# A change to a kernel

A Trainium2 kernel in Tile for eight cores. Each change is traced through the code before it is run; then its result is given, and at the end why.

## The inputs

From the reference program:

~~~python
kernel_name = 'mk_prb_d1_jaxref_r8_2254c7'
~~~

The reference program's inputs, by name, type and shape, before any split over the cores:

~~~text
L0_attn_x: bfloat16 [2, 1024, 512]
L0_attn_wq_a: bfloat16 [192, 512]
L0_attn_q_norm_w: bfloat16 [192]
L0_attn_wq_b: bfloat16 [6144, 192]
L0_attn_wkv_a: bfloat16 [128, 512]
L0_attn_kv_norm_w: bfloat16 [64]
L0_attn_wkv_b: bfloat16 [8192, 64]
L0_attn_wo: bfloat16 [512, 4096]
L0_ffn_w12: bfloat16 [1024, 512]
L0_ffn_b12: bfloat16 [1024]
L0_ffn_w3: bfloat16 [512, 512]
L0_ffn_b3: bfloat16 [512]
~~~

## The kernel

This version passes the check below.

~~~python
from collections import deque
import numpy as np
import ml_dtypes
import concourse.bass as bass
from concourse import mybir
BF = mybir.dt.bfloat16
F16 = mybir.dt.float16
F32 = mybir.dt.float32
AF = mybir.ActivationFunctionType
ALU = mybir.AluOpType
ET = mybir.EngineType
G8 = [list(range(8))]
C8 = ("core_a", "core_b", "hbm")
def input_shard_spec():
    return {
        "L0_attn_x": ("core_a", None, None),
        "L0_attn_wq_b": (C8, None),
        "L0_attn_wkv_b": (C8, None),
        "L0_attn_wo": (None, C8),
        "L0_ffn_w12": (C8, None),
        "L0_ffn_w3": (C8, None),
    }
def _tables():
    bf = ml_dtypes.bfloat16
    ident = np.eye(128, dtype=np.float32)
    perm = np.zeros((128, 128), np.float32)
    for hh in range(2):
        for i in range(32):
            for two in range(2):
                perm[hh * 64 + 2 * i + two, hh * 64 + two * 32 + i] = 1
    swap = np.zeros((128, 128), np.float32)
    swap[np.arange(128) ^ 32, np.arange(128)] = 1
    const = np.concatenate([ident, perm, swap], axis=1).astype(bf)
    freqs = (1.0 / 10000.0 ** (np.arange(0, 64, 2, dtype=np.float32) / np.float32(64))).astype(np.float32)
    tabk = np.zeros((4, 128, 128), np.float32)
    tabq = np.zeros((4, 128, 512), np.float32)
    mask = np.zeros((4, 128, 128), np.float32)
    p = np.arange(128)
    for j in range(4):
        tok = 4 * np.arange(256) + j
        ang = (tok[None, :].astype(np.float32) * freqs[p % 32][:, None]).astype(np.float32)
        sign = np.where((p % 64) < 32, -1.0, 1.0)[:, None]
        tabq[j, :, 0:256] = np.cos(ang)
        tabq[j, :, 256:512] = np.sin(ang) * sign
        for i in range(2):
            t = (512 * i + 4 * p + j)[:, None].astype(np.float32)
            a = (t * freqs[None, :]).astype(np.float32)
            tabk[j, :, 32 * i:32 * i + 32] = np.cos(a)
            tabk[j, :, 64 + 32 * i:96 + 32 * i] = np.sin(a)
        key = 4 * (p % 32) + p // 32
        ok = (key[:, None] <= (4 * np.arange(32) + j)[None, :]).astype(np.float32)
        mask[j] = np.tile(ok, (1, 4))
    col = np.arange(1024)
    tok = 128 * (col // 128) + 4 * (col % 32) + (col % 128) // 32
    thr = np.zeros((4, 128, 32), np.float32)
    for j in range(4):
        thr[j] = 128 * (np.arange(32) % 8)[None, :] + (4 * (p % 32) + j)[:, None]
    return const, tabk, tabq.astype(np.float16), mask.astype(bf), tok.astype(np.float32)[None, :], thr
def kernel(tc, ins, outs):
    nc = tc.nc
    out = outs[0]
    x = ins["L0_attn_x"]
    const_np, tabk_np, tabq_np, mask_np, tok_np, thr_np = _tables()
    const_d = nc.inline_tensor(const_np, name="const_tab")
    tabk_d = nc.inline_tensor(tabk_np, name="ropek_tab")
    tabq_d = nc.inline_tensor(tabq_np, name="ropeq_tab")
    tok_d = nc.inline_tensor(tok_np, name="tok_tab")
    thr_d = nc.inline_tensor(thr_np, name="thr_tab")
    mask_d = nc.inline_tensor(mask_np, name="mask_tab")
    with (
        tc.sbuf_pool(name="sb", bufs=1) as sb,
        tc.sbuf_pool(name="wk", bufs=2) as wk,
        tc.sbuf_pool(name="pt", bufs=6) as pt,
        tc.psum_pool(name="ps", bufs=1) as ps,
    ):
        def S_tile(shape, dt, name):
            return ps.tile(shape, dt, tag="S", bufs=3, name=name)
        def M_tile(shape, dt, name):
            return ps.tile(shape, dt, tag="M", bufs=2, name=name)
        W1all = sb.tile([128, 2, 8, 512], BF, name="W1all")
        kall = sb.tile([128, 8, 256], BF, name="kall")
        fall = sb.tile([128, 8, 768], BF, name="fall")
        oall = sb.tile([128, 2, 8, 512], BF, name="oall")
        og = sb.tile([128, 8 * 1026], BF, name="og")
        ogr = sb.tile([128, 8, 1024], BF, name="redo_og")
        def row(ap):
            return ap.rearrange("j p f -> p (j f)")
        cst = sb.tile([128, 384], BF, name="cst")
        wqn = sb.tile([128, 4, 192], BF, name="wqn")
        wkvb = sb.tile([128, 8, 64], BF, name="wkvb")
        wqp = sb.tile([64, 4, 192], BF, name="wqp")
        wkva = sb.tile([128, 512], BF, name="wkva")
        wqa = sb.tile([96, 2, 512], BF, name="wqa")
        w12 = sb.tile([128, 512], BF, name="w12")
        w3 = sb.tile([64, 512], BF, name="w3")
        xq = sb.tile([128, 2, 512], BF, name="xq")
        tabk = sb.tile([128, 128], F32, name="tabk")
        tabq = sb.tile([128, 512], F16, name="tabq")
        mask = sb.tile([128, 128], BF, name="mask")
        wo = sb.tile([128, 4, 512], BF, name="wo")
        kvw = sb.tile([128, 64], BF, name="kvw")
        b3 = sb.tile([128, 512], BF, name="b3")
        qnw_b = sb.tile([96, 2], BF, name="qnw_b")
        b12_b = sb.tile([128, 8], BF, name="b12_b")
        wqb = ins["L0_attn_wq_b"].rearrange("(h d) k -> d h k", h=4)
        man = tc.manual_schedule(engines={ET.PE, ET.Activation, ET.DVE, ET.Pool, ET.SP})
        col = tc.collective(replica_groups=G8, shared_outs=[W1all[:], kall[:], fall[:], oall[:], og[:], ogr[:]], sems=10, stream="w")
        ident, perm_p, perm_s = cst[:, 0:128], cst[:, 128:256], cst[:, 256:384]
        epsq = sb.tile([128, 2], F32, name="epsq")
        wd = sb.tile([128, 512], BF, name="wd")
        Cv = sb.tile([128, 8, 65], BF, name="Cv")
        def rstd_of(dst, var, eps, mul, n):
            t = wk.tile([128, n], F32, tag="rs_t", name="rs_t")
            nc.scalar.activation(out=t[:], in_=var, func=AF.Ln, scale=mul, bias=epsq[:, eps:eps + 1])
            nc.scalar.activation(out=dst, in_=t[:], func=AF.Exp, scale=-0.5)
        with man, col as cc:
            j_sp = nc.sync.partition_id() % 4
            b_dve = nc.vector.partition_id() // 4
            nc.gpsimd.memset(wd[:], 0.0)
            nc.gpsimd.memset(epsq[:, 0:1], 1e-5)
            nc.gpsimd.memset(epsq[:, 1:2], 1e-6)
            nc.gpsimd.memset(Cv[:, :, 64:65], 1.0)
            xs = x[0].rearrange("(i p j) h -> p i j h", p=128, j=4)
            nc.scalar.dma_start(out=cst[:], in_=const_d[:, :])
            nc.scalar.dma_start(out=wkva[:], in_=ins["L0_attn_wkv_a"][:, :])
            nc.scalar.preload_act_table_set("natural_log_exp_and_others")
            for i in range(2):
                nc.sync.dma_start(out=xq[:, i:i + 1, :], in_=xs[:, i:i + 1, bass.ds(j_sp, 1), :].rearrange("p i j h -> p i (j h)"))
            nc.sync.dma_start(out=wqa[:], in_=ins["L0_attn_wq_a"].rearrange("(k p) h -> p k h", p=96))
            nc.sync.dma_start(out=wqn[:], in_=wqb[0:128])
            nc.sync.dma_start(out=wkvb[:], in_=ins["L0_attn_wkv_b"].rearrange("(h d) c -> d h c", d=128))
            nc.sync.dma_start(out=wqp[:], in_=wqb[128:192])
            nc.sync.dma_start(out=tabk[:], in_=row(tabk_d[bass.ds(j_sp, 1), :, :]))
            nc.sync.dma_start(out=kvw[:], in_=ins["L0_attn_kv_norm_w"].rearrange("(o c) -> o c", o=1).to_broadcast([128, 64]))
            nc.sync.dma_start(out=qnw_b[:], in_=ins["L0_attn_q_norm_w"].rearrange("(k p) -> p k", p=96))
            nc.sync.dma_start(out=wo[:], in_=ins["L0_attn_wo"].rearrange("(n p) d -> p n d", p=128))
            def loads_behind_w1():
                nc.gpsimd.memset(tabq[0:1, 0:1], 0.0)
                nc.sync.dma_start(out=tabq[:], in_=row(tabq_d[bass.ds(j_sp, 1), :, :]))
            def loads_behind_k():
                nc.gpsimd.memset(w12[0:1, 0:1], 0.0)
                nc.sync.dma_start(out=w12[:], in_=ins["L0_ffn_w12"][:, :])
                nc.sync.dma_start(out=w3[:], in_=ins["L0_ffn_w3"][:, :])
                nc.sync.dma_start(out=mask[:], in_=row(mask_d[bass.ds(j_sp, 1), :, :]))
                nc.sync.dma_start(out=b12_b[:], in_=ins["L0_ffn_b12"].rearrange("(r p) -> p r", p=128))
                nc.sync.dma_start(out=b3[:], in_=ins["L0_ffn_b3"].rearrange("(o c) -> o c", o=1).to_broadcast([128, 512]))
            s_w1, s_k, s_f, s_o, s_g = cc.sems[0:2], cc.sems[2], cc.sems[3], cc.sems[4:6], cc.sems[6:10]
            def send(dst, src, sem):
                inc = cc.remote_dma_broadcast_einops(dst, src, remote_sem=sem, repeat="R p f -> S p R f")
                cc.wait_inc(sem, inc, acquire=[dst])
            def bank(tag, shape, dt, name):
                return ps.tile(shape, dt, tag=tag, bufs=1, name=name)
            wps = bank("pv1", [128, 512], F32, "wps")
            def spin(n, w=512):
                for _ in range(n):
                    nc.tensor.matmul(wps[:, 0:w], wd[:, 0:128], wd[:, 0:w], start=True, stop=True)
            spin(3)
            wkvaT = sb.tile([128, 4, 128], BF, name="wkvaT")
            pst = S_tile([128, 4, 128], BF, "wkvaT_ps")
            for kc in range(4):
                nc.tensor.transpose(pst[:, kc, :], wkva[:, 128 * kc:128 * kc + 128], ident)
            nc.scalar.copy(out=wkvaT[:], in_=pst[:])
            spin(2)
            wqaT = sb.tile([128, 4, 192], BF, name="wqaT")
            pst = bank("acc", [128, 4, 192], BF, "wqaT_ps")
            for kc in range(4):
                for kh in range(2):
                    nc.tensor.transpose(pst[:, kc, 96 * kh:96 * kh + 96], wqa[:, kh, 128 * kc:128 * kc + 128], ident[0:96, 0:96])
            st = sb.tile([128, 2, 6], F32, name="st")
            mv = sb.tile([128, 2, 2], F32, name="mv")
            for i in range(2):
                nc.vector.bn_stats(out=st[:, i, :], in_=xq[:, i, :])
            for i in range(2):
                nc.vector.bn_aggr(out=mv[:, i, :], in_=st[:, i, :])
            rs = sb.tile([128, 2], F32, name="rs")
            rstd_of(rs[:], mv[:, :, 1], 0, 1.0, 2)
            nc.scalar.copy(out=wqaT[:], in_=pst[:])
            xn = sb.tile([128, 2, 512], BF, name="xn")
            for i in range(2):
                nc.vector.tensor_scalar(out=xn[:, i, :], in0=xq[:, i, :], scalar1=mv[:, i, 0:1], scalar2=rs[:, i:i + 1],
                                        op0=ALU.subtract, op1=ALU.mult)
            spin(3)
            xT = sb.tile([128, 4, 256], BF, name="xT")
            for i in range(2):
                px = M_tile([128, 4, 128], BF, "xT_ps")
                for kc in range(4):
                    nc.tensor.transpose(px[:, kc, :], xn[:, i, 128 * kc:128 * kc + 128], ident)
                if i == 0:
                    nc.scalar.copy(out=xT[:, :, 0:128], in_=px[:])
                else:
                    nc.vector.tensor_copy(out=xT[:, :, 128:256], in_=px[:])
            W1 = sb.tile([96, 2, 2, 2, 128], BF, name="W1")
            qcps = S_tile([96, 2, 2, 2, 64], F32, "qc_ps")
            for p in range(2):
                for kh in range(2):
                    for hh in range(2):
                        h = 2 * p + hh
                        nc.tensor.matmul(qcps[:, p, kh, 1 - hh, :], wqn[:, h, 96 * kh:96 * kh + 96], wkvb[:, 2 * h, :],
                                         start=True, stop=True)
            nc.scalar.copy(out=W1[:, :, 0].rearrange("a p k c -> a p (k c)"), in_=qcps[:].rearrange("a p k h c -> a p (k h c)"))
            peps = S_tile([96, 2, 2, 2, 64], BF, "pe_ps")
            for h in range(4):
                for kh in range(2):
                    nc.tensor.transpose(peps[:, h // 2, kh, h % 2, :], wqp[:, h, 96 * kh:96 * kh + 96], perm_p[0:64, 0:64])
            nc.vector.tensor_copy(out=W1[:, 0, 1], in_=peps[:, 0].rearrange("a k h c -> a k (h c)"))
            def w1_send(p):
                send(W1all[0:96, p], W1[:, p].rearrange("a t k c -> a (t k c)"), s_w1[p])
            w1_send(0)
            loads_behind_w1()
            kvps = [bank(tag, [128, 2, 64], F32, "kv_ps") for tag in ("pv0", "acc")]
            for part in range(2):
                for i in range(2):
                    for kc in range(4):
                        nc.tensor.matmul(kvps[part][:, i, :], xT[:, kc, 128 * i:128 * i + 128], wkvaT[:, kc, 64 * part:64 * part + 64],
                                         start=kc == 0, stop=kc == 3)
            qaps = S_tile([128, 2, 192], F32, "qa_ps")
            for i in range(2):
                for kc in range(4):
                    nc.tensor.matmul(qaps[:, i, :], xT[:, kc, 128 * i:128 * i + 128], wqaT[:, kc, :], start=kc == 0, stop=kc == 3)
            ssq = sb.tile([128, 2], F32, name="kssq")
            junk = sb.tile([128, 192], F32, name="junk")
            for i in range(2):
                nc.scalar.activation(out=junk[:, 0:64], in_=kvps[0][:, i, :], func=AF.Square, accum_out=ssq[:, i:i + 1])
            kcat = sb.tile([128, 2, 128], BF, name="kcat")
            kpay = sb.tile([128, 256], BF, name="kpay")
            pe = kvps[1][:].rearrange("p i (f two) -> p two i f", two=2)
            rt = sb.tile([128, 2, 2, 2, 32], F32, name="rt")
            for t in range(2):
                tab = tabk[:, 64 * t:64 * t + 64].rearrange("p (i f) -> p i f", i=2)
                for two in range(2):
                    nc.vector.tensor_tensor(out=rt[:, t, two], in0=pe[:, two], in1=tab, op=ALU.mult)
            krs = sb.tile([128, 2], F32, name="krs")
            rstd_of(krs[:], ssq[:], 1, 1.0 / 64, 2)
            qssq = sb.tile([128, 2], F32, name="qssq")
            for i in range(2):
                nc.scalar.activation(out=junk[:], in_=qaps[:, i, :], func=AF.Square, accum_out=qssq[:, i:i + 1])
            qrs = sb.tile([128, 2], F32, name="qrs")
            rstd_of(qrs[:], qssq[:], 1, 1.0 / 192, 2)
            nc.vector.tensor_tensor(out=kcat[:, :, 0:32], in0=rt[:, 0, 0], in1=rt[:, 1, 1], op=ALU.subtract)
            nc.vector.tensor_tensor(out=kcat[:, :, 32:64], in0=rt[:, 1, 0], in1=rt[:, 0, 1], op=ALU.add)
            kTps = S_tile([128, 256], BF, "kT_ps")
            for i in range(2):
                nc.vector.scalar_tensor_tensor(out=kcat[:, i, 64:128], in0=kvps[0][:, i, :], scalar=krs[:, i:i + 1], in1=kvw[:],
                                               op0=ALU.mult, op1=ALU.mult)
            woT = sb.tile([128, 4, 512], BF, name="woT")
            wops = [bank(("pv1", "acc")[hp], [128, 2, 512], BF, "wo_ps") for hp in range(2)]
            def wo_trans(hp):
                for hh in range(2):
                    h = 2 * hp + hh
                    for nb in range(4):
                        nc.tensor.transpose(wops[hp][:, hh, 128 * nb:128 * nb + 128], wo[:, nb, 128 * h:128 * h + 128], ident)
            wo_trans(0)
            for i in range(2):
                nc.tensor.transpose(kTps[:, 128 * i:128 * i + 128], kcat[:, i, :], ident)
            qan = sb.tile([128, 2, 192], BF, name="qan")
            for i in range(2):
                nc.scalar.activation(out=qan[:, i, :], in_=qaps[:, i, :], func=AF.Copy, scale=qrs[:, i:i + 1])
            nc.scalar.preload_act_table_set("exp_and_others")
            nc.vector.tensor_copy(out=kpay[:], in_=kTps[:])
            send(kall[:], kpay[:], s_k)
            loads_behind_k()
            qnw = sb.tile([96, 2], F32, name="qnw")
            nc.vector.tensor_copy(out=qnw[:], in_=qnw_b[:])
            qaT = sb.tile([96, 2, 256], BF, name="qaT")
            qTps = [S_tile([96, 256], BF, f"qT_ps{kh}") for kh in range(2)]
            wo_trans(1)
            for kh in range(2):
                for i in range(2):
                    nc.tensor.transpose(qTps[kh][:, 128 * i:128 * i + 128], qan[:, i, 96 * kh:96 * kh + 96], ident)
                nc.vector.tensor_scalar(out=qaT[:, kh, :], in0=qTps[kh][:], scalar1=qnw[:, kh:kh + 1], scalar2=None, op0=ALU.mult)
            nc.vector.tensor_copy(out=W1[:, 1, 1], in_=peps[:, 1].rearrange("a k h c -> a k (h c)"))
            w1_send(1)
            nc.vector.tensor_copy(out=woT[:, 2:4, :], in_=wops[1][:])
            QA_all = sb.tile([128, 4, 8, 4, 32], BF, name="QA_all")
            QB_all = sb.tile([128, 4, 8, 4, 32], BF, name="QB_all")
            QAs = [QA_all[:, sp] for sp in range(4)]
            QBs = [QB_all[:, sp] for sp in range(4)]
            cosq = [tabq[:, 128 * tb:128 * tb + 128].unsqueeze(1).to_broadcast([128, 4, 128]) for tb in range(2)]
            sinq = [tabq[:, 256 + 128 * tb:384 + 128 * tb].unsqueeze(1).to_broadcast([128, 4, 128]) for tb in range(2)]
            def qp_mm(sp, tb, ty, alloc):
                p, u = sp // 2, sp % 2
                pq = alloc([128, 4, 128], F32, f"q{ty}_ps")
                for rr in range(4):
                    for kh in range(2):
                        nc.tensor.matmul(pq[:, rr, :], W1all[0:96, p, 4 * u + rr, ty * 256 + kh * 128:ty * 256 + kh * 128 + 128],
                                         qaT[:, kh, 128 * tb:128 * tb + 128], start=kh == 0, stop=kh == 1)
                return pq
            def qv(t, lo, tb):
                return t[lo:lo + 64, 4 * tb:4 * tb + 4].rearrange("p g h m -> p h g m")
            def sv(t, lo):
                return t[lo:lo + 64].rearrange("p h (g m) -> p h g m", m=32)
            def qc_evict(sp, tb, pqc):
                nc.scalar.copy(out=qv(QBs[sp], 0, tb), in_=sv(pqc, 0))
                nc.vector.tensor_copy(out=qv(QAs[sp], 64, tb), in_=sv(pqc, 64))
            def rope_cos(raw, tb, eng):
                t1 = wk.tile([128, 4, 128], BF, tag="t1", bufs=6, name="t1")
                eng.tensor_tensor(out=t1[:], in0=raw, in1=cosq[tb], op=ALU.mult)
                return t1
            def rope_sin(swp, tb):
                t2 = wk.tile([128, 4, 128], BF, tag="t2", name="t2")
                nc.vector.tensor_tensor(out=t2[:], in0=swp, in1=sinq[tb], op=ALU.mult)
                return t2
            def rope_add(sp, tb, t1, t2):
                nc.vector.tensor_tensor(out=qv(QAs[sp], 0, tb), in0=sv(t1, 0), in1=sv(t2, 0), op=ALU.add)
                nc.gpsimd.tensor_tensor(out=qv(QBs[sp], 64, tb), in0=sv(t1, 64), in1=sv(t2, 64), op=ALU.add)
                ready_q.add((tb, sp))
            def qproj_pe(sp, tb, pq=None):
                if pq is None:
                    pq = qp_mm(sp, tb, 1, E_tile)
                raw = wk.tile([128, 4, 128], BF, tag="raw", bufs=4, name="raw")
                if tb:
                    nc.scalar.copy(out=raw[:], in_=pq[:])
                else:
                    nc.vector.tensor_copy(out=raw[:], in_=pq[:])
                t1 = rope_cos(raw[:], tb, nc.gpsimd)
                swp = wk.tile([128, 4, 128], BF, tag="swp", bufs=4, name="swp")
                for a in range(4):
                    b = a ^ 1
                    nc.sync.dma_start(out=swp[32 * a:32 * a + 32], in_=raw[32 * b:32 * b + 32])
                push(0, lambda: rope_add(sp, tb, t1, rope_sin(swp[:], tb)), at=now[0] + (6 if now[0] < 8 else 12))
            def qproj_c(sp, tb, pq=None):
                qc_evict(sp, tb, pq or qp_mm(sp, tb, 0, E_tile))
            ready_q = set()
            fillers = deque()
            now = [0]
            def push(cost, fn, *args, at=0, ready=lambda: True, front=False):
                (fillers.appendleft if front else fillers.append)((at, cost, lambda: fn(*args), ready))
            def next_filler(step, credit):
                for f in fillers:
                    if f[0] <= step and (f[1] == 0 or credit > 0) and f[3]():
                        fillers.remove(f)
                        return f
                return None
            n_early = [0]
            def E_tile(shape, dt, name):
                n_early[0] += 1
                if n_early[0] % 3 == 0 and now[0] < 33:
                    return bank("acc", shape, dt, name)
                return M_tile(shape, dt, name)
            def send_o(p):
                send(oall[:, p], opay[:, p, :], s_o[p])
            KA = sb.tile([128, 8, 4, 32], BF, name="KA")
            KB = sb.tile([128, 8, 4, 32], BF, name="KB")
            def k_select(K, flip):
                for lo, hi in (((0, 128),) if not flip else ((0, 64), (64, 128))):
                    src = (lo + 64 * flip) % 128
                    nc.vector.tensor_copy(out=K[lo:hi].rearrange("p k j m -> p j k m"),
                                          in_=kall[src:src + hi - lo, bass.ds(b_dve * 4, 4), :].rearrange("p j (k m) -> p j k m", m=32))
            pqe = qp_mm(0, 1, 1, M_tile)
            pqc = qp_mm(0, 1, 0, S_tile)
            raw = wk.tile([128, 4, 128], BF, tag="raw", bufs=4, name="raw")
            nc.scalar.copy(out=raw[:], in_=pqe[:])
            sw = bank("pv0", [128, 4, 128], F32, "sw_ps")
            nc.tensor.matmul(sw[:], perm_s, raw[:].rearrange("p r f -> p (r f)"), start=True, stop=True)
            nc.scalar.copy(out=qv(QAs[0], 64, 1), in_=sv(pqc, 64))
            nc.scalar.copy(out=qv(QBs[0], 0, 1), in_=sv(pqc, 0))
            t1 = rope_cos(raw[:], 1, nc.vector)
            t2 = rope_sin(sw[:], 1)
            k_select(KA, 0)
            rope_add(0, 1, t1, t2)
            k_select(KB, 1)
            fpay = sb.tile([128, 768], BF, name="fpay")
            pq1 = [qp_mm(1, 1, 1, M_tile), qp_mm(1, 1, 0, M_tile)]
            pst = bank("pv0", [128, 768], BF, "f_ps")
            for kc in range(4):
                nc.tensor.transpose(pst[:, 128 * kc:128 * kc + 128], w12[:, 128 * kc:128 * kc + 128], ident)
            for mc in range(4):
                nc.tensor.transpose(pst[:, 512 + 64 * mc:576 + 64 * mc], w3[:, 128 * mc:128 * mc + 128], ident[0:64, 0:64])
            nc.vector.tensor_copy(out=fpay[:], in_=pst[:])
            send(fall[:], fpay[:], s_f)
            KAf = KA[:].rearrange("p k j m -> p k (j m)")
            KBf = KB[:].rearrange("p k j m -> p k (j m)")
            def values():
                cps = bank("acc", [128, 8, 64], BF, "c_ps")
                for k in range(8):
                    nc.tensor.transpose(cps[:, k, :], KBf[0:64, k, :], ident[0:64, 0:64])
                nc.vector.tensor_copy(out=Cv[:, :, 0:64], in_=cps[:])
            opay = sb.tile([128, 2, 512], BF, name="opay")
            def wo_absorb(p):
                pso = E_tile([128, 512], F32, "ov_ps")
                for hh in range(2):
                    h = 2 * p + hh
                    nc.tensor.matmul(pso[64 * hh:64 * hh + 64, :], wkvb[:, 2 * h + 1, :], woT[:, h, :], start=True, stop=True)
                nc.vector.tensor_copy(out=opay[:, p, :], in_=pso[:])
            def send_outs():
                for p in range(2):
                    send_o(p)
            b12 = sb.tile([128, 8], F32, name="b12")
            b12h = sb.tile([128, 8], F32, name="b12h")
            xb = sb.tile([128, 2, 512], F32, name="xb")
            x4 = sb.tile([128, 4, 256], BF, name="x4")
            osb = sb.tile([128, 1026], BF, name="osb")
            rall = sb.tile([128, 2, 8, 4], F32, name="rall")
            scale = 1.0 / float(np.sqrt(np.float32(192.0)))
            def bias_prep():
                nc.gpsimd.tensor_copy(out=b12[:], in_=b12_b[:])
                nc.gpsimd.tensor_scalar(out=b12h[:], in0=b12_b[:], scalar1=0.5, scalar2=None, op0=ALU.mult)
            def small_prep():
                for i in range(2):
                    nc.gpsimd.tensor_tensor(out=xb[:, i, :], in0=xq[:, i, :], in1=b3[:], op=ALU.add)
            def ffn1(m):
                pf = E_tile([128, 2, 256], F32, "f12_ps")
                for t in range(2):
                    for kc in range(4):
                        nc.tensor.matmul(pf[:, t, :], fall[:, 4 * t + m, 128 * kc:128 * kc + 128], xT[:, kc, :],
                                         start=kc == 0, stop=kc == 3)
                th = wk.tile([128, 256], F32, tag="th", bufs=4, name="th")
                a = wk.tile([128, 256], F32, tag="fa", name="fa")
                v = wk.tile([128, 256], F32, tag="fv", bufs=3, name="fv")
                nc.scalar.activation(out=th[:], in_=pf[:, 0, :], func=AF.Tanh, scale=0.5, bias=b12h[:, m:m + 1])
                nc.vector.tensor_scalar(out=a[:], in0=pf[:, 0, :], scalar1=b12[:, m:m + 1], scalar2=0.5, op0=ALU.add, op1=ALU.mult)
                nc.vector.scalar_tensor_tensor(out=v[:], in0=pf[:, 1, :], scalar=b12[:, 4 + m:5 + m], in1=a[:], op0=ALU.add, op1=ALU.mult)
                nc.gpsimd.tensor_tensor(out=th[:], in0=th[:], in1=v[:], op=ALU.mult)
                nc.gpsimd.tensor_tensor(out=x4[:, m, :], in0=th[:], in1=v[:], op=ALU.add)
            accs = {}
            def halves(tb):
                return [(0, 512)] if tb == 1 else [(0, 256), (256, 512)]
            parts = {}
            def accumulate(tb, lhs, rhs, only=None):
                if tb not in accs:
                    accs[tb] = [ps.tile([128, hi - lo], F32, tag=("acc", "M")[n], bufs=n + 1, name=f"acc{tb}{n}")
                                for n, (lo, hi) in enumerate(halves(tb))]
                for n, (lo, hi) in enumerate(halves(tb)):
                    if only in (None, n):
                        k = parts[tb, n] = parts.get((tb, n), 0) + 1
                        for c in range(4):
                            nc.tensor.matmul(accs[tb][n][:], lhs(c), rhs(c, lo, hi), start=k == 1 and c == 0,
                                             stop=k == 5 and c == 3, skip_group_check=True)
                        if k == 5:
                            push(0, ship, tb, n)
            def ffn2(tb):
                accumulate(tb, lambda c: x4[:, c, 128 * tb:128 * tb + 128],
                           lambda c, lo, hi: fall[:, lo // 64:hi // 64, 512 + 64 * c:576 + 64 * c])
            OTs, shipped = {}, []
            def otrans(tb, sp, On):
                tp = (S_tile if now[0] > n_steps else M_tile)([128, 4, 128], BF, "oT_ps")
                for g in range(4):
                    nc.tensor.transpose(tp[:, g, :], On[:, g, :], ident)
                OT = wk.tile([128, 4, 4, 32], BF, tag="OT", bufs=5, name="OT")
                nc.vector.tensor_copy(out=OT[:], in_=tp[:].rearrange("p g (h m) -> p h g m", h=4))
                OTs[tb, sp] = OT
                if tb == 0 and sp == 3:
                    check_rows()
                push(1050, oproj, tb, sp, at=max(now[0] + 2, 38) if tb or sp == 0 else 1 << 20, ready=lambda: tb or 0 in accs)
            def oproj(tb, sp, only=None):
                p, u = sp // 2, sp % 2
                OT = OTs[tb, sp]
                accumulate(tb, lambda h: OT[:, h].rearrange("p g m -> p (g m)"),
                           lambda h, lo, hi: oall[:, p, 4 * u + h, lo:hi], only)
            ov = out.rearrange("b (i p j) h -> i p b j h", p=128, j=4)
            def ship(tb, n):
                lo, hi = halves(tb)[n]
                w = hi - lo
                base = 512 * (1 - tb) + lo
                pw = w + 2 * n
                part = osb[:, base:base + pw]
                got = og[:, 8 * base:8 * (base + pw)].rearrange("p (r f) -> p r f", r=8)
                nc.vector.tensor_tensor(out=part[:, 0:w], in0=accs[tb][n][:], in1=xb[:, tb, lo:hi], op=ALU.add)
                send(got, part, s_g[0 if tb else 1 + n])
                for b in range(2):
                    eng = nc.scalar if b and tb == 0 else nc.sync
                    eng.dma_start(out=ov[tb][:, b, :, lo:hi], in_=got[:, 4 * b:4 * b + 4, 0:w])
                shipped.extend([tb, now[0] + 2])
            def check_rows():
                ok = wk.tile([128, 64], F32, tag="ok", name="ok")
                rflat = rall[:].rearrange("p a b c -> p (a b c)")
                nc.vector.tensor_scalar(out=ok[:], in0=rflat, scalar1=1e-30, scalar2=None, op0=ALU.is_ge)
                nc.vector.scalar_tensor_tensor(out=ok[:], in0=rflat, scalar=1e25, in1=ok[:], op0=ALU.is_le, op1=ALU.mult)
                nc.vector.tensor_reduce(out=osb[:, 1024:1025], in_=ok[:], axis=mybir.AxisListType.X, op=ALU.min)
                nc.vector.memset(osb[:, 1025:1026], 0.0)
            def redo_flag():
                got = og[:, 8 * 768:8 * 1026].rearrange("p (r f) -> p r f", r=8)
                lo = sb.tile([128, 2], BF, name="lo")
                nc.vector.tensor_reduce(out=lo[:, 0:1], in_=got[:, :, 256], axis=mybir.AxisListType.X, op=ALU.min)
                fp = S_tile([1, 1], F32, "flag_ps")
                nc.tensor.matmul(fp[:], lo[:, 0:1], Cv[:, 0, 64:65], start=True, stop=True)
                flag = sb.tile([1, 1], mybir.dt.int32, name="flag")
                nc.vector.tensor_scalar(out=flag[:], in0=fp[:], scalar1=127.5, scalar2=None, op0=ALU.is_lt)
                return nc.values_load(flag[0:1, 0:1], min_val=0, max_val=1)
            def redo_with_row_max():
                tok = sb.tile([128, 1024], F32, name="tok")
                thr = sb.tile([128, 32], F32, name="thr")
                nc.sync.dma_start(out=tok[:], in_=tok_d[:, :].to_broadcast([128, 1024]))
                nc.sync.dma_start(out=thr[:], in_=row(thr_d[bass.ds(j_sp, 1), :, :]))
                OT_all = W1all[:, 0].rearrange("p r (a f) -> p (r a) f", f=128)
                Pm = W1all[:, 1, 0:2, :].rearrange("p r f -> p (r f)")
                PT = W1all[:, 1, 2:4, :].rearrange("p r (a f) -> p (r a) f", f=128)
                qt = [sb.tile([128, 128], BF, name=f"redo_q{s}") for s in range(2)]
                sm = sb.tile([128, 1024], F32, name="redo_s")
                Onr = sb.tile([128, 128], BF, name="redo_on")
                col = sb.tile([128, 4], F32, name="redo_col")
                with tc.For_i(0, 32, 1) as it:
                    for s in range(2):
                        Qf = (QA_all, QB_all)[s][:].rearrange("p a g h m -> p (a g) (h m)")
                        nc.vector.tensor_copy(out=qt[s][:], in_=Qf[:, bass.ds(it, 1), :].rearrange("p o f -> p (o f)"))
                        nc.vector.tensor_scalar(out=sm[:], in0=tok[:], scalar1=thr[:, bass.ds(it, 1)], scalar2=-3e38,
                                                op0=ALU.is_gt, op1=ALU.mult)
                        for hf in range(2):
                            sp_ = S_tile([128, 512], F32, "rs_ps")
                            nc.tensor.matmul(sp_[:], qt[s][:], (KAf, KBf)[s][:, 4 * hf:4 * hf + 4, :], start=True, stop=True)
                            part = sm[:, 512 * hf:512 * hf + 512]
                            nc.vector.tensor_tensor(out=part, in0=sp_[:], in1=part, op=ALU.add)
                        nc.vector.tensor_reduce(out=col[:, 0:1], in_=sm[:], axis=mybir.AxisListType.X, op=ALU.max)
                        nc.vector.tensor_scalar(out=col[:, 1:2], in0=col[:, 0:1], scalar1=-scale, scalar2=None, op0=ALU.mult)
                        nc.scalar.activation(out=Pm, in_=sm[:], func=AF.Exp, scale=scale, bias=col[:, 1:2],
                                             accum_out=col[:, 2:3])
                        tp = M_tile([128, 8, 128], BF, "rt_ps")
                        for k in range(8):
                            nc.tensor.transpose(tp[:, k, :], Pm[:, 128 * k:128 * k + 128], ident)
                        nc.vector.tensor_copy(out=PT, in_=tp[:])
                        po = bank("pv0", [128, 64], F32, "ro_ps")
                        for k in range(8):
                            nc.tensor.matmul(po[:], PT[:, k, :], Cv[:, k, 0:64], start=k == 0, stop=k == 7)
                        nc.vector.reciprocal(out=col[:, 3:4], in_=col[:, 2:3])
                        nc.vector.tensor_scalar(out=Onr[:, 64 * s:64 * s + 64], in0=po[:], scalar1=col[:, 3:4], scalar2=None,
                                                op0=ALU.mult)
                    to = bank("pv1", [128, 128], BF, "rot_ps")
                    nc.tensor.transpose(to[:], Onr[:], ident)
                    nc.vector.tensor_copy(out=OT_all[:, bass.ds(it, 1), :].rearrange("p o f -> p (o f)"), in_=to[:])
                osr = sb.tile([128, 1024], BF, name="redo_os")
                OTv = OT_all.rearrange("p (a g) (h m) -> p a g h m", a=4, h=4)
                for tb in range(2):
                    acc = bank("acc", [128, 512], F32, "ra_ps")
                    for mc in range(4):
                        nc.tensor.matmul(acc[:], x4[:, mc, 128 * tb:128 * tb + 128], fall[:, :, 512 + 64 * mc:576 + 64 * mc],
                                         start=mc == 0, stop=False)
                    for sp in range(4):
                        for h in range(4):
                            OTc = wk.tile([128, 4, 32], BF, tag="OTc", name="OTc")
                            nc.vector.tensor_copy(out=OTc[:], in_=OTv[:, sp, 4 * tb:4 * tb + 4, h, :])
                            nc.tensor.matmul(acc[:], OTc[:].rearrange("p g m -> p (g m)"), oall[:, sp // 2, 4 * (sp % 2) + h, :],
                                             start=False, stop=sp == 3 and h == 3)
                    nc.vector.tensor_tensor(out=osr[:, 512 * tb:512 * tb + 512], in0=acc[:], in1=xb[:, tb, :], op=ALU.add)
                send(ogr[:], osr[:], s_g[3])
                for tb in range(2):
                    for b in range(2):
                        nc.sync.dma_start(out=ov[tb][:, b], in_=ogr[:, 4 * b:4 * b + 4, 512 * tb:512 * tb + 512])
            def chunk_list(tb):
                o = 4 * tb
                diag = [[(s, o + g, o + g) for g in range(4)] for s in (0, 1)]
                row = [[[(s, k, o + g) for g in range(4)] for k in range(o)] for s in (0, 1)]
                misc = [[(s, o, o + 1), (s, o, o + 2), (s, o, o + 3), (s, o + 2, o + 3)] for s in (0, 1)]
                mix = [(s, o + 1, o + g) for s in (0, 1) for g in (2, 3)]
                if not tb:
                    return [diag[0], misc[0], mix, diag[1], misc[1]], [1, 0, 2, 3, 4]
                ch = [diag[0], row[0][0], row[0][1], row[0][2], diag[1], row[1][0], row[1][1], mix, row[1][2],
                      misc[0], row[0][3], misc[1], row[1][3]]
                return ch, [1, 2, 3, 5, 6, 7, 8, 9, 10, 0, 11, 12, 4]
            steps, pvseq = [], []
            for tb in (1, 0):
                for sp in range(4):
                    ch, order = chunk_list(tb)
                    first = len(steps)
                    steps += [(tb, sp, c, ch[c]) for c in range(len(ch))]
                    pvseq += [first + c for c in order]
            Ptiles, pvt, Ons, masks = {}, {}, {}, deque()
            def emit_S(n):
                tb, sp, c, ch = steps[n]
                Q = (QAs[sp], QBs[sp])
                dg = (0, 4) if tb else (0, 3)
                sps = S_tile([128, 512], F32, "s_ps")
                i = 0
                while i < 4:
                    e = i
                    while e < 3 and ch[e + 1][:2] == ch[i][:2] and ch[e + 1][2] == ch[e][2] + 1:
                        e += 1
                    s, k, g0 = ch[i]
                    w = e - i + 1
                    nc.tensor.matmul(sps[:, 128 * i:128 * (i + w)], (KAf, KBf)[s][:, k, :],
                                     Q[s][:, g0:g0 + w].rearrange("p g h m -> p (g h m)"), start=True, stop=True)
                    i = e + 1
                P = pt.tile([128, 4, 128], BF, tag="Pd" if c in dg else "P", bufs=5 if c in dg else 6, name="P")
                nc.scalar.activation(out=P[:].rearrange("p u f -> p (u f)"), in_=sps[:], func=AF.Exp, scale=scale)
                if c in dg:
                    masks.append((n + 2, P))
                Ptiles[n] = P
            def emit_PV(n):
                tb, sp, c, ch = steps[n]
                if (tb, sp) not in pvt:
                    pvt[tb, sp] = [ps.tile([128, 512], F32, tag=f"pv{s}", bufs=1, name=f"pv{s}") for s in range(2)]
                    pvt[tb, sp].append([0, 0])
                total = sum(1 for t in steps if t[0] == tb and t[1] == sp for (s, k, g) in t[3] if s == 0)
                P = Ptiles.pop(n)
                for i, (s, k, g) in enumerate(ch):
                    cnt = pvt[tb, sp][2]
                    gg = g % 4
                    nc.tensor.matmul(pvt[tb, sp][s][:, gg * 65:gg * 65 + 65], P[:, i, :], Cv[:, k, :],
                                     start=cnt[s] == 0, stop=cnt[s] == total - 1, skip_group_check=True)
                    cnt[s] += 1
                    if cnt[s] == total:
                        if (tb, sp) not in Ons:
                            Ons[tb, sp] = wk.tile([128, 4, 128], BF, tag="On", name="On")
                        On = Ons[tb, sp]
                        pvv = pvt[tb, sp][s][:, 0:260].rearrange("p (g c) -> p g c", c=65)
                        rv = rall[:, tb, 2 * sp + s, :]
                        nc.vector.reciprocal(out=rv, in_=pvv[:, :, 64])
                        nc.vector.tensor_tensor(out=On[:, :, 64 * s:64 * s + 64], in0=pvv[:, :, 0:64],
                                                in1=rv.unsqueeze(2).to_broadcast([128, 4, 64]), op=ALU.mult)
                        if cnt[1 - s] == total:
                            after_set(tb, sp, On)
            def after_set(tb, sp, On):
                push(300 * (tb or sp != 2), otrans, tb, sp, On, at=now[0] + 3 + tb, front=True)
                if tb == 1 and sp == 2:
                    push(1050, ffn2, 1, at=now[0] + 2)
                if tb == 1 and sp == 3:
                    push(1050, ffn2, 0, ready=lambda: 1 in shipped and now[0] >= shipped[1])
            def wo_evict():
                nc.vector.tensor_copy(out=woT[:, 0:2, :], in_=wops[0][:])
            qproj_pe(1, 1, pq1[0])
            nc.scalar.copy(out=qv(QBs[1], 0, 1), in_=sv(pq1[1], 0))
            push(0, values, at=1)
            push(0, lambda: nc.vector.tensor_copy(out=qv(QAs[1], 64, 1), in_=sv(pq1[1], 64)), at=3)
            push(0, wo_evict, at=4)
            push(530, wo_absorb, 0, at=5)
            push(530, wo_absorb, 1, at=7)
            push(0, send_outs, at=8)
            push(0, bias_prep, at=12)
            for sp, tb, at in ((2, 1, 8), (3, 1, 10), (0, 0, 14)):
                push(530, qproj_pe, sp, tb, at=at)
                push(530, qproj_c, sp, tb, at=at)
            for m in range(4):
                push(1050, ffn1, m, at=16 + 2 * m)
            for sp in (1, 2, 3):
                push(530, qproj_pe, sp, 0, at=20)
                push(530, qproj_c, sp, 0, at=20)
            push(0, small_prep, at=30)
            credit = -800
            n_steps = len(steps)
            for i in range(n_steps + 4):
                now[0] = i
                if i < n_steps:
                    assert steps[i][:2] in ready_q
                    emit_S(i)
                if i >= 4:
                    emit_PV(pvseq[i - 4])
                if masks and masks[0][0] <= i:
                    P = masks.popleft()[1]
                    nc.vector.tensor_tensor(out=P[:], in0=P[:], in1=mask[:].unsqueeze(1).to_broadcast([128, 4, 128]), op=ALU.mult)
                credit = min(credit + 325, 900)
                while True:
                    f = next_filler(i, credit if i <= n_steps else 0)
                    if f is None:
                        break
                    credit -= f[1]
                    f[2]()
            order = [f for f in fillers if f[1] == 1050][:1] + [f for f in fillers if f[1] == 300]
            for f in order:
                fillers.remove(f)
                f[2]()
            assert parts[0, 0] == 3 and len(fillers) == 2
            fillers.clear()
            for n in range(2):
                for sp in (2, 3):
                    oproj(0, sp, n)
                while fillers:
                    next_filler(1 << 20, 1)[2]()
            redo = redo_flag()
            with tc.If(redo):
                redo_with_row_max()
~~~

## The check

Each version is built for the chip and then run in the instruction-level simulator with its race detector on. The run must end, and the outputs must be finite and agree with the reference within bounds. A version can fail by a data race, a semaphore race, a deadlock, NaN or inf, wrong values, a read of memory that it has not written, or a refusal by the build. The simulator fills memory that was never written with NaN and refuses most reads of bytes that still belong to an earlier tile. Tile gives a tile its slot at its first write; tiles of one tag take their slots in the order in which the code first writes them, while other ready work may be reordered; a deadlock over slots is found when the kernel is built.

## Change 1, to the kernel above

~~~diff
--- before.py
+++ after.py
@@ -314,9 +314,9 @@
                     nc.vector.tensor_copy(out=raw[:], in_=pq[:])
                 t1 = rope_cos(raw[:], tb, nc.gpsimd)
                 swp = wk.tile([128, 4, 128], BF, tag="swp", bufs=4, name="swp")
-                for a in range(4):
-                    b = a ^ 1
-                    nc.sync.dma_start(out=swp[32 * a:32 * a + 32], in_=raw[32 * b:32 * b + 32])
+                for a in range(2):
+                    nc.sync.dma_start(out=swp[:].rearrange("(b t p) r m -> t b p (r m)", b=2, t=2)[a],
+                                      in_=raw[:].rearrange("(b t p) r m -> t b p (r m)", b=2, t=2)[1 - a])
                 push(0, lambda: rope_add(sp, tb, t1, rope_sin(swp[:], tb)), at=now[0] + (6 if now[0] < 8 else 12))
             def qproj_c(sp, tb, pq=None):
                 qc_evict(sp, tb, pq or qp_mm(sp, tb, 0, E_tile))
@@ -367,7 +367,6 @@
             for mc in range(4):
                 nc.tensor.transpose(pst[:, 512 + 64 * mc:576 + 64 * mc], w3[:, 128 * mc:128 * mc + 128], ident[0:64, 0:64])
             nc.vector.tensor_copy(out=fpay[:], in_=pst[:])
-            send(fall[:], fpay[:], s_f)
             KAf = KA[:].rearrange("p k j m -> p k (j m)")
             KBf = KB[:].rearrange("p k j m -> p k (j m)")
             def values():
@@ -611,6 +610,10 @@
             push(0, values, at=1)
             push(0, lambda: nc.vector.tensor_copy(out=qv(QAs[1], 64, 1), in_=sv(pq1[1], 64)), at=3)
             push(0, wo_evict, at=4)
+            def send_ffn():
+                nc.vector.tensor_copy(out=fpay[0:1, 0:1], in_=fpay[0:1, 0:1])
+                send(fall[:], fpay[:], s_f)
+            push(0, send_ffn, at=4)
             push(530, wo_absorb, 0, at=5)
             push(530, wo_absorb, 1, at=7)
             push(0, send_outs, at=8)
~~~

### Trace

1. The diff, in order.
   - Hunk 1, `qproj_pe`: four DMAs of 32 partitions from `raw` to `swp` become two, whose SBUF operands are `rearrange("(b t p) r m -> t b p (r m)", b=2, t=2)` indexed by `a` and `1 - a`. Tags `raw` and `swp`, 4 slots each; SP queue.
   - Hunk 2: `send(fall[:], fpay[:], s_f)` goes from behind the `fpay` copy.
   - Hunk 3: `send_ffn`, pushed at cost 0 with `at=4`, copies `fpay[0:1, 0:1]` onto itself on VectorE and then sends with `s_f`.

2. Hunk 1 by logical index. The partition is `64*b + 32*t + p`. For a=0 the destination is t=0, rows 0-31 and 64-95, and the source is t=1, rows 32-63 and 96-127. For a=1 the two swap. The old loop had 0<-1, 1<-0, 2<-3, 3<-2 in blocks of 32. The intended permutation is the same and covers all 128 rows once, so the index arithmetic closes.

3. Is each new operand legal for a DMA on SBUF? Indexing `t` leaves dims b (count 2, step 64 rows), p (count 32, step one row) and a run of 512 bf16, 1,024 bytes. In flat elements with a row of 512 this is [[32768, 2], [512, 32], [1, 512]]. The leading dim is b, so p, a non-leading dim, steps whole partitions. The old operands `swp[32 * a:32 * a + 32]` had the partition as dim 0 alone. The Trainium skill's DMA page states that such an SBUF-side pattern builds and runs but mis-addresses: the partition comes from dim 0 only, and later steps are applied inside that partition's row. Its exemption is a destination walked through a DGE shape register; nothing printed uses one here.

4. Followed by hand with that rule, for a=0. The source starts at partition 32, b=1 gives partition 96, and p = 0..31 steps 1,024 bytes each along that one partition. At p=0 the read is the real row of `raw`. At p=1 it is the 1,024 bytes after this slot, at p=31 it starts 31,744 bytes after the slot's start. The four `raw` slots total 4 KiB, so most of the 32 KiB span lies outside the tag. The destination likewise reaches partitions 0 and 64 only, with 31 KiB past the `swp` slot.

5. What is read afterwards? `rope_sin(swp[:], tb)` reads all 128 partitions through `nc.vector.tensor_tensor(out=t2[:], in0=swp, ...)`. For a=0 only partitions 0 and 64 of the tile are written, for a=1 only 32 and 96. The first user is `qproj_pe(1, 1, pq1[0])`, the first write of tag `swp` in the code, since set (0, 1) swaps through `perm_s` on TensorE. Partitions 1-31 and the rest therefore have no writer under that tile. Even before that, the DMA source reads bytes outside `raw` that belong to other tiles or to nothing yet. The stray writes may also overlap neighbouring tiles with no order, a further possible race. The finding rests on the simulator following the chip's addressing; if it used the flat indexing, step 2 would hold. The builder's own check on such an operand is not printed.

6. Hunk 2 and the wait that goes with it. `send` holds both the broadcast and `cc.wait_inc(sem, inc, acquire=[dst])`, and both move together, so `s_f` still has one send and one wait per core. Readers of `fall` are `ffn1`, pushed at `16 + 2 * m`, and `ffn2` behind it. `send_ffn` has cost 0 and no `ready` condition, so it leaves the queue at i=4 whatever the credit. `fall` is acquired before the first reader is traced.

7. Hunk 3 in detail. `fpay` is fully written by the copy from `pst` (512 + 256 = 768 columns) before the self-copy, so its read is of written bytes. One element in and out of the same SBUF address is legal on VectorE and its value does not change. `pst` still frees `pv0` through the first copy, before `emit_PV` at i=4 claims that bank. Send order becomes w1 p0, k, w1 p1, f at 4, o at 8, the same on every core. This closes.

8. Closures: `swp`, `t1`, `sp`, `tb` are locals of one `qproj_pe` call, so the delayed lambda binds the right tile. Slot counts are unchanged.

9. Weighing. The moved send is sound. The partition-splitting DMA operand is the fault: it comes at the first `qproj_pe`, on every schedule. Its source leaves `raw`, and `swp` is left mostly unwritten before `rope_sin` reads it. The expected first failure is a read of unwritten or foreign bytes. A builder refusal, wrong values, or a pass under flat indexing remain the alternatives.

Verdict before the run: it reads memory that it has not written, or goes out of bounds (chance of passing: 32 in 100).

### Result

The version read memory that it had not written, or went out of bounds.

~~~text
concourse.bass_interp.WorkerFailure: Worker process crashed during simulation: 1 (exit code 1), 2 (exit code 1), 3 (exit code 1), 4 (exit code 1), 5 (exit code 1), 6 (exit code 1), 7 (exit code 1), 8 (exit code 1)
Worker 1 raised ValueError: raw_412: access pattern [[32768, 2], [1, 16384]] at element offset 16384, with 2-byte elements, spans bytes [0, 32768) of each partition, counted from the tensor's first byte there, but the tensor's bytes there are [0, 1024). On trn2 a run past the end does not wrap into the next partition: it lands on whatever is allocated after the tensor in the same one. Keep the access inside the tensor, or allocate one tensor that covers the whole range
(The other workers' errors are in this exception's `raised`, and on stderr.)
~~~

## Why change 1 failed

Another version passed the same check. Against the failing version:

~~~diff
--- before.py
+++ after.py
@@ -314,9 +314,9 @@
                     nc.vector.tensor_copy(out=raw[:], in_=pq[:])
                 t1 = rope_cos(raw[:], tb, nc.gpsimd)
                 swp = wk.tile([128, 4, 128], BF, tag="swp", bufs=4, name="swp")
-                for a in range(2):
-                    nc.sync.dma_start(out=swp[:].rearrange("(b t p) r m -> t b p (r m)", b=2, t=2)[a],
-                                      in_=raw[:].rearrange("(b t p) r m -> t b p (r m)", b=2, t=2)[1 - a])
+                for a in range(4):
+                    b = a ^ 1
+                    nc.sync.dma_start(out=swp[32 * a:32 * a + 32], in_=raw[32 * b:32 * b + 32])
                 push(0, lambda: rope_add(sp, tb, t1, rope_sin(swp[:], tb)), at=now[0] + (6 if now[0] < 8 else 12))
             def qproj_c(sp, tb, pq=None):
                 qc_evict(sp, tb, pq or qp_mm(sp, tb, 0, E_tile))
~~~

The failing operand is `raw[:].rearrange("(b t p) r m -> t b p (r m)", b=2, t=2)[1 - a]`. At a=0 it starts at partition 32. With 512 bf16 per row, that is 32 * 512 = 16384 elements, the offset in the message. Dim b steps 64 * 512 = 32768, and the p rows and the run of 512 merge into [1, 16384], so the pattern is [[32768, 2], [1, 16384]].

The rule, stated on the skill's DMA page and applied in the message: the partition comes from dim 0 only, and later dims run on inside that partition. So 16384 elements, 32768 bytes, would be read in each of partitions 32 and 96, where `raw` holds 1024 bytes each. The simulator refuses the access.

That this is the first `qproj_pe` call is likely; the message names only `raw_412`. The `swp` destination has the same steps and counts and is not named in the message.

The repair's `swp[32 * a:32 * a + 32]` and `raw[32 * b:32 * b + 32]` step one row in dim 0 and keep each 1024-byte run inside its row, which cures the fault. It leaves `send_ffn` in place, so the moved send was not the cause.

A chip is harmed too: the skill's DMA page records such patterns as measured on trn2 to build, run and mis-address.

The trace in hindsight. Steps 3 and 4 decided it: they derived the pattern, named the dim 0 rule and put the source at partitions 32 and 96. The result settles step 5's doubt about the builder's own check, since the refusal came during simulation, and its doubt whether the simulator follows the chip's addressing or flat indexing. Step 5's later read of unwritten `swp` and its possible race were not reached (not run). Steps 6 and 7 cleared the moved send, and the passing version keeps it. Step 6's list of the readers of `fall` is incomplete: `redo_with_row_max` reads it too, but it is traced later still, so the step's conclusion holds.

To carry over. When a change folds several SBUF partition-block DMAs into one by a rearrange, write out the resulting [step, count] list: the partitions may come from dim 0 only, and every later dim must stay inside one partition's row of the tile.
